# A change to a kernel

A Trainium2 kernel in raw Bass. Each change is traced through the code before it is run; then its result is given, and at the end why.

## The inputs

From the reference program:

~~~python
kernel_name = 'mk_adaln_attn_ffn_d2_seqx_r8_8de148'
~~~

The reference program's inputs, by name, type and shape:

~~~text
x: float32 [16, 128, 128]
cond_1024: float32 [16, 128]
L0_attn_key: float32 [256, 2, 128]
L0_attn_value: float32 [256, 2, 128]
L0_attn_in_proj_weight: float32 [384, 128]
L0_attn_out_weight: float32 [128, 128]
L0_cond2_weight_matrix: float32 [256, 128]
L0_cond2_W_proj: float32 [128, 128]
L0_cond2_b_proj: float32 [128]
L0_ffn_W_fc: float32 [512, 128]
L0_ffn_b_fc: float32 [512]
L0_ffn_A_fc: float32 [16, 128]
L0_ffn_B_fc: float32 [512, 16]
L0_ffn_W_proj: float32 [128, 512]
L0_ffn_b_proj: float32 [128]
L0_ffn_A_proj: float32 [16, 512]
L0_ffn_B_proj: float32 [128, 16]
L1_cond_Wx: float32 [128, 128]
L1_cond_Wh: float32 [128, 128]
L1_cond_b: float32 [128]
L1_attn_w_a: float32 [128, 128]
L1_attn_w_x: float32 [128, 128]
L1_attn_w_out: float32 [128, 64]
L1_attn_mat_v_real: float32 [64, 64]
L1_attn_mat_v_imag: float32 [64, 64]
L1_attn_last_hidden_real: float32 [64]
L1_attn_last_hidden_imag: float32 [64]
L1_cond2_Wxz: float32 [128, 128]
L1_cond2_bxz: float32 [128]
L1_cond2_Whz: float32 [128, 128]
L1_cond2_bhz: float32 [128]
L1_cond2_Wxr: float32 [128, 128]
L1_cond2_bxr: float32 [128]
L1_cond2_Whr: float32 [128, 128]
L1_cond2_bhr: float32 [128]
L1_cond2_Wxh: float32 [128, 128]
L1_cond2_bxh: float32 [128]
L1_cond2_Whh: float32 [128, 128]
L1_cond2_bhh: float32 [128]
L1_cond2_Whq: float32 [128, 128]
L1_cond2_bhq: float32 [128]
L1_ffn_Win: float32 [128, 64]
L1_ffn_bin_: float32 [64]
L1_ffn_W1: float32 [64, 16]
L1_ffn_b1: float32 [64, 16]
L1_ffn_W2: float32 [64, 16]
L1_ffn_b2: float32 [64]
L1_ffn_Wout: float32 [64, 128]
L1_ffn_bout: float32 [128]
~~~

## The kernel

This version passes the check below. Parts that the changes do not touch are left out, as marked.

~~~python
from contextlib import ExitStack
import numpy as np
import concourse.bass as bass
import concourse.mybir as mybir
F32 = mybir.dt.float32
F16 = mybir.dt.float16
BF16 = mybir.dt.bfloat16
I32 = mybir.dt.int32
ACT = mybir.ActivationFunctionType
ALU = mybir.AluOpType
AX = mybir.AxisListType
B, T, D = 16, 128, 128
TOK = B * T
NH, HD = 16, 8
F = 512
FB = F // 128
R = 16
NI = 64
NK = 8
CT = 8
CH = CT * B
NCH = T // CT
TILE = 512
NT = TOK // TILE
HB = B // 2
NEWTON_PER_CHUNK = 2
NEWTON_PER_TILE = (4, 3, 3, 0)
RSQRT_MAGIC = float(0x5f3759df)
RSQRT_STEPS = 3
QMAX = 127.0
ROUND = 12582912.0
def bc(ap, axis, n):
    v = ap.unsqueeze(axis)
    return v.to_broadcast(list(v.shape[:axis]) + [n] + list(v.shape[axis + 1:]))
def build(nc, d, out):
    with ExitStack() as ctx:
        def sb(name, shape, dt=F32):
            return ctx.enter_context(nc.sbuf_tensor(name, shape, dt))
        def sem(name):
            return ctx.enter_context(nc.semaphore(name))
        psum = ctx.enter_context(nc.psum_tensor("psum", [128, 8, 512], F32))
        bank = [psum[:, i, :] for i in range(8)]
        x_all = sb("x_all", [128, TOK])
        cond = sb("cond", [128, B])
        w_qkv = sb("w_qkv", [128, 3, 128])
        w_o = sb("w_o", [128, 128])
        ident = sb("ident", [128, 128])
        ones = sb("ones", [128, 128])
# ... lines 49 to 83 left out
        srec = sb("srec", [128, NT, TILE // B])
        qin = sb("qin", [128, 2, CH])
        q_par = sb("q_par", [128, 2, 2, CH])
        kbd = sb("kbd", [128, 2, CT, 8, 16])
        v_s = sb("v_s", [128, 2, 3, 128], BF16)
# ... lines 89 to 95 left out
        prec = sb("prec", [128, NH])
        pt_par = sb("pt_par", [128, 2, 2, CH])
        attn = sb("attn", [128, NH, HD])
        attn_t = sb("attn_t", [128, CH])
        xx = sb("xx", [128, 2, 128])
        dd = sb("dd", [128, 128])
# ... lines 102 to 160 left out
        hg_lo = sb("hg_lo", [128, B], F16)
        y_g = sb("y_g", [128, 2 * CH])
        s_ff = sb("s_ff", [128, 2 * CH])
        relu = sb("relu", [128, NK, 2 * CH])
        w2_d = sb("w2_d", [128, NK, 64])
        g_s = sb("g_s", [128, 2 * CH])
        ld_w, ld_u, ld_att, ld_ff, ld_v, ld_rec, ld_l1 = (
            sem(n) for n in ("ld_w", "ld_u", "ld_att", "ld_ff", "ld_v", "ld_rec", "ld_l1"))
# ... lines 169 to 176 left out
        (s_qin, s_qk, s_v, s_qpar, s_kbd, s_v1, s_v2, s_vs, s_vrep, s_vbd, s_sc, s_pmax, s_psub, s_exp, s_psum, s_prec,
         s_pt, s_ptb, s_pv, s_att, s_attt, s_attc, s_o, s_res) = (sem(n) for n in (
             "s_qin", "s_qk", "s_v", "s_qpar", "s_kbd", "s_v1", "s_v2", "s_vs", "s_vrep", "s_vbd", "s_sc", "s_pmax",
             "s_psub", "s_exp", "s_psum", "s_prec", "s_pt", "s_ptb", "s_pv", "s_att", "s_attt", "s_attc", "s_o",
             "s_res"))
        (n_t, n_d, n_x, n_ev) = (sem(n) for n in ("n_t", "n_d", "n_x", "n_ev"))
        (f_lg, f_lgc, f_fc, f_ge, f_pr, f_x) = (sem(n) for n in ("f_lg", "f_lgc", "f_fc", "f_ge", "f_pr", "f_x"))
# ... lines 184 to 196 left out
        def _(sp):
            def load_x(t):
                at = slice(TILE * t, TILE * t + TILE)
                sp.dma_start(x_all[:, at], d["x"][:, at]).then_inc(ld_x[t], 16)
            load_x(0)
            load_x(1)
            for dst, src in ((w_qkv[:, :, :], "w_qkv"), (kmask[:, :], "kmask"), (vmask[:, :], "vmask")):
                sp.dma_start(dst, d[src]).then_inc(ld_att, 16)
            for dst, src in ((ident[:, :], "ident"), (w_ff[:, :, :], "w_ff")):
                sp.dma_start(dst, d[src]).then_inc(ld_w, 16)
            for dst, src in ((rep_f[:, :, :], "rep"), (w_o[:, :], "w_o")):
                sp.dma_start(dst, d[src]).then_inc(ld_att, 16)
            load_x(2)
# ... lines 210 to 220 left out
            with sp.Fori(0, NCH // 2) as p:
                sp.wait_ge(q_x, 2 * p + 2)
                sp.dma_start(out[:, bass.ds(p * 2 * CH, 2 * CH)],
                             x_all[:, bass.ds(p * 2 * CH, 2 * CH)]).then_inc(stored, 16)
            sp.wait_ge(stored, 16 * (NCH // 2))
        W_LOADS, U_LOADS, ATT_LOADS, FF_LOADS, V_LOADS, L1_LOADS = 16 * 2, 16 * 3, 16 * 5, 16 * 3, 16 * 2, 16 * 18
# ... lines 227 to 258 left out
        ZEROS = 7
        NEWTONS = NEWTON_PER_CHUNK * NCH + sum(NEWTON_PER_TILE)
        def newtons_before(t):
            return NEWTON_PER_CHUNK * NCH + sum(NEWTON_PER_TILE[:t])
        def fc_psum(t, k):
            return bank[2 + k] if t == 0 else bank[2 + k % 2]
        def proj_psum(t):
            return bank[6] if t < NT - 1 else bank[7]
        FFN_AT = ({1: (2, 3), 2: (4, 5), 3: (6, 7)}, {5: (0, 1)})
        RELU_AT = ({0: (6,), 1: (7,)}, {4: (0, 1), 5: (2, 3), 6: (4, 5)})
        def gate(w, par):
            return bank[2 * par + w % 2][:, CH * (w // 2):CH * (w // 2) + CH]
        @block.tensor
        def _(pe):
            pe.wait_ge(zeros_set, 1)
            def cond_sum(t):
                pe.wait_ge(c_prod, t + 1)
                pe.matmul(bank[t][:, :], ones[:, :], prod[:, t, :], start=True, stop=True).then_inc(c_sum, 1)
            pe.wait_ge(ld_u, U_LOADS)
            pe.matmul(bank[5][:, 0:B], c2_w[:, 0, :], cond[:, :], start=True, stop=True).then_inc(u_1, 1)
            cond_sum(0)
            pe.wait_ge(u_g, 1)
            pe.matmul(bank[5][:, B:2 * B], c2_w[:, 1, :], u_c2[:, :], start=True, stop=True).then_inc(u_2, 1)
            pe.wait_ge(n_fro, 1)
            pe.matmul(bank[7][:, 0:1], ones[:, :], fro[:, 0:1], start=True, stop=True).then_inc(n_sum, 1)
            cond_sum(1)
            def low_rank():
                pe.wait_ge(ld_ff, FF_LOADS)
                pe.wait_ge(s_psub, NCH)
                pe.matmul(bank[2][:, :], a_ff[:, 0:128], b_ff[:, 0:F], start=True, stop=True).then_inc(w_lora, 1)
                for k in range(FB):
                    mm = pe.matmul(bank[3][:, 128 * k:128 * k + 128], a_ff[:, 128 + 128 * k:256 + 128 * k],
                                   b_ff[:, F:F + 128], start=True, stop=True)
                mm.then_inc(w_lora, 1)
            def newton_t(n):
                if isinstance(n, int) and n == 0:
                    pe.wait_ge(n_x0, 1)
                else:
                    pe.wait_ge(n_ev, n)
                pe.matmul(bank[7][:, 0:128], a_t[:, :], xx[:, 0, :], start=True, stop=True).then_inc(n_t, 1)
            def newton_x(n):
                pe.wait_ge(n_d, n + 1)
                pe.matmul(bank[7][:, 128:256], xx[:, 1, :], dd[:, :], start=True, stop=True)
                pe.matmul(bank[7][:, 256:384], dd[:, :], xx[:, 1, :], start=True, stop=True).then_inc(n_x, 1)
            def qk(c, par):
                pe.wait_ge(s_qin, c + 1)
                if not (isinstance(c, int) and c == 0):
                    pe.wait_ge(s_kbd, c)
                pe.matmul(bank[4][:, 0:128], w_qkv[:, 0, :], qin[:, par, :], start=True, stop=True)
                pe.matmul(bank[4][:, 128:256], w_qkv[:, 1, :], qin[:, par, :], start=True, stop=True).then_inc(s_qk, 1)
            def v_(c, par):
                if isinstance(c, int) and c == 0:
                    pe.wait_ge(u_w, 1)
                elif not (isinstance(c, int) and c == 1):
                    pe.wait_ge(s_ptb, 2 * c - 2)
                pe.matmul(bank[5][:, 256:384], qin[:, par, :], w_qkv[:, 2, :],
                          start=True, stop=True).then_inc(s_v, 1)
            def ff_logits(t):
                pe.wait_ge(s_res, NCH // NT * (t + 1))
                if t == 0:
                    pe.wait_ge(s_vbd, 2 * NCH)
                if t >= 1:
                    pe.wait_ge(f_lgc, t)
                pe.matmul(bank[0][:, :], c2_w[:, 2, :], x_all[:, TILE * t:TILE * t + TILE],
                          start=True, stop=True).then_inc(f_lg, 1)
            def attention(c, par, front, back, ahead, ahead2):
                n, odd, b = NEWTON_PER_CHUNK * c, 1 - par, c - 1
                if front:
                    pe.wait_ge(s_kbd, c + 1)
                    if back:
                        pe.wait_ge(s_vs, c + 1)
                if back:
                    pe.wait_ge(s_exp, c)
                    for h in range(2):
                        mm = pe.transpose(bank[5][:, 128 * h:128 * h + 128], probs[:, 8 * h:8 * h + 8, :], ident[:, :])
                    mm.then_inc(s_pt, 1)
                if front:
                    for g in range(4):
                        for h in range(2):
                            for o in range(2):
                                mm = pe.matmul(psum[32 * g:32 * g + 32, 2 + h, 0:128],
                                               q_par[64 * h:64 * h + 64, par, o, 32 * g:32 * g + 32],
                                               kbd[64 * h:64 * h + 64, par, 2 * g + o, :, :],
                                               start=(o == 0), stop=(o == 1))
                    mm.then_inc(s_sc, 1)
                if back:
                    newton_x(n - 1)
                if ahead:
                    qk(c + 1, odd)
                if not front:
                    low_rank()
                if front:
                    pe.wait_ge(s_vs, c + 1)
                    if back:
                        pe.wait_ge(s_vbd, 2 * c)
                    for pos in range(CT):
                        for part in range(3):
                            mm = pe.matmul(bank[pos // 4][:, 128 * (pos % 4):128 * (pos % 4) + 128],
                                           rep[:, pos, :], v_s[:, par, part, :],
                                           start=(part == 0), stop=(part == 2))
                        if pos % 4 == 3:
                            mm.then_inc(s_vrep, 1)
                        if pos == 3:
                            newton_t(n)
                if ahead:
                    v_(c + 1, odd)
                if back:
                    pe.wait_ge(s_ptb, 2 * c)
                    pe.wait_ge(s_vbd, 2 * c)
                if front:
                    newton_x(n)
                if back:
                    for g in range(4):
                        for h in range(2):
                            for o in range(2):
                                mm = pe.matmul(bank[6][32 * g:32 * g + 32, 64 * h:64 * h + 64],
                                               pt_par[:, o, h, 32 * g:32 * g + 32],
                                               vbd[:, odd, 2 * (2 * g + o) + h, :, :],
                                               start=(o == 0), stop=(o == 1))
                    mm.then_inc(s_pv, 1)
                if not front:
                    ff_logits(0)
                if front:
                    newton_t(n + 1)
                if back:
                    pe.wait_ge(s_att, c)
                    pe.transpose(bank[6][:, 128:256], attn[:, :, :], ident[:, :]).then_inc(s_attt, 1)
                if back:
                    pe.wait_ge(s_attc, c)
                    pe.matmul(bank[6][:, 256:384], w_o[:, :], attn_t[:, :], start=True, stop=True).then_inc(s_o, 1)
            pe.wait_ge(ld_att, ATT_LOADS)
            qk(0, 0)
            v_(0, 0)
            pe.wait_ge(ld_w, W_LOADS)
            pe.wait_ge(w_max, 1)
            pe.matmul(bank[6][0:2, 0:128], wmax[:, :], ident[:, :], start=True, stop=True).then_inc(w_row, 1)
            cond_sum(2)
            pe.wait_ge(w_diag, 1)
            pe.matmul(bank[6][:, 128:130], ones[0:2, :], wdiag[:, :], start=True, stop=True).then_inc(w_spread, 1)
            cond_sum(3)
            pe.wait_ge(zeros_set, ZEROS)
            pe.wait_ge(rep_set, 1)
            pe.wait_ge(c_sub, NT)
            run_attention(pe, attention)
            def ff_fc(t, k):
                pe.wait_ge(f_lgc, t + 1)
                if t >= 1:
                    pe.wait_ge(f_ge, FB * t + k - 1)
                pe.matmul(fc_psum(t, k)[:, :], w_eff[:, 0, 128 * k:128 * k + 128], logits[:, t % 2, :],
                          start=True, stop=True).then_inc(f_fc, 1)
            def ff_proj(t, k):
                if 1 <= t < NT - 1:
                    pe.wait_ge(f_x, t)
                pe.wait_ge(f_ge, FB * t + k + 1)
                mm = pe.matmul(proj_psum(t)[:, :], w_eff[:, 1, 128 * k:128 * k + 128], g_ff[:, t % 2, k, :],
                               start=(k == 0), stop=(k == FB - 1))
                if k == FB - 1:
                    mm.then_inc(f_pr, 1)
            def ff_step(t, j):
                n, newtons = newtons_before(t), NEWTON_PER_TILE[t] > 0
                if j == 0:
                    ff_logits(t)
                if 1 <= j <= FB:
                    ff_fc(t, j - 1)
                if j > FB:
                    ff_proj(t, j - FB - 1)
                if j == CT - 1:
                    ff_proj(t, FB - 1)
                if newtons and j in (0, 2, 4):
                    newton_t(n + j // 2)
                if newtons and j in (1, 3, 5):
                    newton_x(n + j // 2)
            pe.wait_ge(w_effs, 2)
            n = newtons_before(0)
            pe.wait_ge(f_lgc, 1)
            newton_t(n)
            ff_fc(0, 0)
            newton_x(n)
            ff_fc(0, 1)
            newton_t(n + 1)
            ff_fc(0, 2)
            newton_x(n + 1)
            ff_fc(0, 3)
            newton_t(n + 2)
            ff_proj(0, 0)
            ff_proj(0, 1)
            newton_x(n + 2)
            newton_t(n + 3)
            ff_proj(0, 2)
            ff_proj(0, 3)
            newton_x(n + 3)
            def out_weights():
                pe.wait_ge(n_ev, NEWTONS)
                for k in range(2):
                    mm = pe.matmul(bank[7][:, 128 * k:128 * k + 128], v_ri[:, k, :], w_out2[0:64, :],
                                   start=True, stop=True)
                mm.then_inc(o_mm, 1)
# ... lines 456 to 460 left out
            def bias(ps, w, first):
                for part in range(3):
                    pe.matmul(ps, b_s[:, part, w, :], ones_b[:, :], start=(first and part == 0), stop=False,
                              skip_group_check=True)
            def rnn_in(k, par):
                pe.matmul(bank[5][:, CH * par:CH * par + CH], w_rnn[:, :], x_all[:, bass.ds(k * CH, CH)],
                          start=True, stop=False, skip_group_check=True)
            def gate_x(w, par, c):
                pe.matmul(gate(w, par), w_gx[:, w, :], x_all[:, bass.ds(c * CH, CH)], start=False,
                          stop=False, skip_group_check=True)
            def four(ps, w, hi, lo, hi_ready, lo_ready, done):
                hi_ready()
                pe.matmul(ps, w_lo[:, w, :], hi, start=False, stop=False, skip_group_check=True)
                pe.matmul(ps, w_hi[:, w, :], hi, start=False, stop=False, skip_group_check=True)
                lo_ready()
                pe.matmul(ps, w_lo[:, w, :], lo, start=False, stop=False, skip_group_check=True)
                pe.matmul(ps, w_hi[:, w, :], lo, start=False, stop=True, skip_group_check=True).then_inc(done, 1)
            def nothing():
                pass
            def scan_ax(par, parts):
                for i in parts:
                    w, h = i // 2, i % 2
                    mm = pe.matmul(bank[4][64 * h:64 * h + 64, NI * w:NI * w + NI], w_ax[:, w, :],
                                   h_rnn[:, par, :, HB * h:HB * h + HB], start=True, stop=True)
                    if i == 7:
                        mm.then_inc(a_mm, 1)
            def scan_y(parts):
                for w in parts:
                    mm = pe.matmul(bank[6][:, 0:CH], g_out[:, w, :], s_all[:, w, :, :], start=(w == 0), stop=(w == 2))
                if 2 in parts:
                    mm.then_inc(y_mm, 1)
            def ffn_g(pair, kks):
                if kks:
                    pe.wait_ge(q_re, NK * pair + kks[-1] + 1)
                for kk in kks:
                    half = 64 * (kk % 2)
                    mm = pe.matmul(bank[7][half:half + 64, 0:2 * CH], w2_d[:, kk, :], relu[:, kk, :],
                                   start=(kk < 2), stop=(kk >= NK - 2))
                    if kk == NK - 1:
                        mm.then_inc(g_mm, 1)
            def tick(k, par, rnn, front, scan, gru, y_, ffn, pair):
                c1, c2, c3, c4 = k - 1, k - 2, k - 3, k - 4
                odd = 1 - par
                for j in range(CT):
                    if gru:
                        n = CT * c3 + j
                        start = isinstance(c3, int) and c3 == 0 and j == 0
                        cols = slice(B * j, B * j + B)
                        hi, lo = (c_hi, c_lo) if start else (hg_hi, hg_lo)
# ... lines 510 to 513 left out
                    if rnn:
                        m = CT * k + j
                        start = isinstance(k, int) and k == 0 and j == 0
                        hi, lo = (c_hi, c_lo) if start else (r_hi, r_lo)
                        four(bank[5][:, CH * par + B * j:CH * par + B * j + B], 0, hi[:, :], lo[:, :],
                             nothing if start else lambda: pe.wait_ge(r_h16, m),
                             nothing if start else lambda: pe.wait_ge(r_low, m), r_mm)
                    if isinstance(k, int) and k < NT - 1:
                        ff_step(k + 1, j)
                    if front and j == 0:
                        pe.wait_ge(r_h, CT * c1 + CT)
                        if not (isinstance(c1, int) and c1 == 0):
                            pe.wait_ge(u_cp, c1)
                        scan_ax(odd, range(4))
                    if y_ and j == 2:
                        pe.wait_ge(g_h, CT * c4 + CT)
                        pe.matmul(bank[6][:, CH * par:CH * par + CH], w_q[:, :], hg[:, par, :, :],
                                  start=True, stop=True).then_inc(y_pe, 1)
                    if scan and j == 3:
# ... lines 533 to 540 left out
                    if front and j == 7:
                        pe.wait_ge(a_xc, c1 + 1)
                        pe.wait_ge(a_roll, c1 + 1)
                        if isinstance(c1, int) and c1 == 0:
                            pe.wait_ge(v_inv, 4)
                        pe.matmul(bank[4][:, 256:384], vinv_r[:, :], xc[:, odd, 1:3, 0:CT, :],
# ... lines 547 to 552 left out
                    if scan and j == 4:
# ... lines 554 to 556 left out
                        pe.wait_ge(x_cp, 2 * c2 + 2)
                        if isinstance(c2, int) and c2 == 0:
                            pe.wait_ge(v_out, 6)
                        scan_y((0, 1))
# ... lines 561 to 563 left out
                    if ffn and par == 1 and j == 3:
                        pe.wait_ge(y_cp, c4 + 1)
                        if not (isinstance(pair, int) and pair == 0):
                            pe.wait_ge(q_x, 2 * pair)
                        pe.matmul(bank[7][:, 256:512], w_in[:, :], y_g[:, :], start=True, stop=True).then_inc(i_mm, 1)
# ... lines 569 to 573 left out
                    if front and j == 7:
                        pe.wait_ge(a_xn, c1 + 1)
                        pe.matmul(bank[4][:, 256:384], vinv_i[:, :], xc[:, odd, 0:2, 0:CT, :],
                                  start=False, stop=True).then_inc(u_mm, 1)
                    if j == 7 and rnn is True and not (isinstance(k, int) and k == NCH - 1):
                        pe.wait_ge(r_h16, CT * k + CT)
                        rnn_in(k + 1, odd)
                    if isinstance(k, int) and k == 1 and j == CT - 1:
                        out_weights()
            pe.wait_ge(f_x, 1)
# ... lines 584 to 586 left out
        def _(act):
# ... lines 588 to 594 left out
            def cond_exp(t):
                act.wait_ge(c_sub, t + 1)
                act.activation(wts[:, TILE * t:TILE * t + TILE], prod[:, t, :], ACT.Exp,
                               scale=float(D) ** -0.5).then_inc(c_exp, 1)
            def newton_ev(n):
                act.wait_ge(n_x, n + 1)
                act.activation(xx[:, :, :], bank[7][:, 128:384], ACT.Copy).then_inc(n_ev, 1)
            def q_parts(c, par):
                act.wait_ge(s_qk, c + 1)
                for o in range(2):
                    src = bank[4][:, 0:CH].rearrange("p (g o s) -> p g o s", g=4, o=2)[:, :, o, :]
                    dst = q_par[:, par, o, :].rearrange("p (g o s) -> p g o s", g=4, o=2)[:, :, o, :]
                    act.activation(dst, src, ACT.Copy).then_inc(s_qpar, 1)
            def k_heads(c, par, heads):
                for h in heads:
                    op = act.activation(kbd[:, par, :, h, :], bank[4][:, 128:256].rearrange("p (o s) -> p o s", o=CT),
                                        ACT.Copy, scale=kmask[:, h:h + 1])
                    if h == 7:
                        op.then_inc(s_kbd, 1)
            def attention(c, par, front, back, ahead, ahead2):
                n, odd = NEWTON_PER_CHUNK * c, 1 - par
                if back:
                    act.wait_ge(s_pt, c)
                    for o in range(2):
                        src = bank[5][:, 0:256].rearrange("p (h g o s) -> p h g o s", h=2, g=4, o=2)[:, :, :, o, :]
                        dst = pt_par[:, o, :, :].rearrange("p h (g o s) -> p h g o s", g=4, o=2)[:, :, :, o, :]
                        act.activation(dst, src, ACT.Copy).then_inc(s_ptb, 1)
                    newton_ev(n - 1)
                if front:
                    act.wait_ge(s_psub, c + 1)
                    if back:
                        act.wait_ge(s_psum, c)
                    act.activation(probs[:, :, :], pshift[:, :, :], ACT.Exp, scale=HD ** -0.5).then_inc(s_exp, 1)
                if ahead:
                    q_parts(c + 1, odd)
                    k_heads(c + 1, odd, range(4))
                if front:
                    newton_ev(n)
                if ahead:
                    k_heads(c + 1, odd, range(4, 8))
                if back:
                    act.wait_ge(s_attt, c)
                    act.activation(attn_t[:, :], bank[6][:, 128:256], ACT.Copy).then_inc(s_attc, 1)
            cond_exp(0)
            cond_exp(1)
# ... lines 640 to 648 left out
            def ff_gelu(t, k):
                act.wait_ge(f_fc, FB * t + k + 1)
                if t >= 2 and k == 0:
                    act.wait_ge(f_pr, t - 1)
                act.activation(g_ff[:, t % 2, k, :], fc_psum(t, k)[:, :], ACT.Gelu,
                               bias=bias_ff[:, k:k + 1]).then_inc(f_ge, 1)
# ... lines 655 to 663 left out
            def ff_step(t, j):
                if NEWTON_PER_TILE[t] and j in (2, 4, 6):
                    newton_ev(newtons_before(t) + j // 2 - 1)
                if 2 <= j < 2 + FB:
                    ff_gelu(t, j - 2)
            act.wait_ge(ld_l1, L1_LOADS)
            act.wait_ge(h0_set, 2)
            def square_step(c1, i):
                act.wait_ge(a_y, (RSQRT_STEPS + 1) * c1 + i + 1)
                act.activation(rsq_t[:, :, :], rsq[:, :, :], ACT.Square).then_inc(a_yy, 1)
            def tick(k, par, rnn, front, scan, gru, y_, ffn, pair):
                c1, c2, c3, c4 = k - 1, k - 2, k - 3, k - 4
                odd = 1 - par
                for j in range(CT):
                    cols = slice(B * j, B * j + B)
                    if isinstance(k, int) and k < NT - 1:
                        ff_step(k + 1, j)
                    if gru:
# ... lines 682 to 688 left out
                    if rnn:
                        m = CT * k + j
                        act.wait_ge(r_mm, m + 1)
                        ps = bank[5][:, CH * par + B * j:CH * par + B * j + B]
                        act.activation(h_rnn[:, par, j, :], ps, ACT.Tanh, bias=b_rnn[:, 0:1]).then_inc(r_h, 1)
                        act.activation(r_hi[:, :], ps, ACT.Tanh, bias=b_rnn[:, 0:1]).then_inc(r_h16, 1)
# ... lines 695 to 703 left out
                    if front and j == 6:
                        roll = xc[:, odd, :, 0, :]
                        if isinstance(c1, int) and c1 == 0:
                            act.activation(roll, h0_3[:, :].unsqueeze(2).to_broadcast([128, 3, HB]),
                                           ACT.Copy).then_inc(a_roll, 1)
# ... lines 709 to 720 left out
                    if y_ and j == 2:
                        act.wait_ge(y_pe, c4 + 1)
                        act.activation(y_g[:, CH * par:CH * par + CH], bank[6][:, CH * par:CH * par + CH],
                                       ACT.Identity, bias=b_q[:, 0:1]).then_inc(y_cp, 1)
                    if front and j == 7:
# ... lines 726 to 729 left out
                    if ffn and par == 0 and j == 4:
                        act.wait_ge(g_mm, pair + 1)
                        act.activation(g_s[:, :], bank[7][:, 0:2 * CH], ACT.Identity,
                                       bias=b2[:, 0:1]).then_inc(g_cp, 1)
                    if ffn and par == 1 and j == 4:
# ... lines 735 to 744 left out
        def _(dve):
            def weights_max():
                dve.wait_ge(w_abs, 1)
                dve.wait_ge(ld_w, W_LOADS)
                dve.tensor_reduce(wmax[:, :], wabs[:, :, :], AX.X, ALU.max).then_inc(w_max, 1)
            def weights_top():
                dve.wait_ge(w_row, 1)
                dve.tensor_reduce(wtop[:, :], bank[6][0:2, 0:128], AX.X, ALU.max).then_inc(w_top, 1)
                dve.wait_ge(w_top, 1)
                dve.tensor_scalar(wdiag[:, :], ident[0:2, 0:2], wtop[:, 0:1], None, ALU.mult).then_inc(w_diag, 1)
            def weights_scale():
# ... lines 756 to 758 left out
                dve.wait_ge(s_div, 1)
                dve.scalar_tensor_tensor(wrem[:, 1, :], wrem[:, 0, :], -QMAX - 1, top, ALU.mult, ALU.add).then_inc(s_div, 1)
                dve.wait_ge(s_div, 2)
                dve.tensor_tensor(wrem[:, 2, :], wrem[:, 1, :], wrem[:, 0, :], ALU.add).then_inc(s_div, 1)
                dve.wait_ge(s_div, 3)
                dve.scalar_tensor_tensor(wscale[:, :], wrem[:, 2, :], 1.0 / QMAX, wrem[:, 0, :],
                                         ALU.mult, ALU.add).then_inc(w_scale, 1)
                dve.wait_ge(w_scale, 1)
                dve.reciprocal(winv[:, :], wscale[:, :]).then_inc(s_div, 1)
                dve.wait_ge(s_div, 4)
            def weights_round():
                for k in range(2):
                    dve.tensor_scalar(wq[:, k, :], w_ff[:, k, :], winv[:, k:k + 1], None, ALU.mult).then_inc(w_quot, 1)
                dve.wait_ge(w_quot, 2)
                dve.tensor_scalar(wq2[:, :, :], wq[:, :, :], ROUND, ROUND, ALU.add, ALU.subtract).then_inc(q_setup, 1)
            def weights_error():
                dve.wait_ge(q_setup, 2)
                dve.tensor_scalar(wq[:, :, :], wq2[:, :, :], -QMAX - 1, QMAX, ALU.max, ALU.min).then_inc(q_setup, 1)
                dve.wait_ge(q_setup, 3)
                for k in range(2):
                    dve.scalar_tensor_tensor(wq2[:, k, :], wq[:, k, :], wscale[:, k:k + 1], w_ff[:, k, :],
                                             ALU.mult, ALU.subtract).then_inc(w_err, 1)
            def newton_norm():
                dve.wait_ge(ld_v, V_LOADS)
                dve.tensor_tensor(dd[:, :], a_n[:, :], a_n[:, :], ALU.mult).then_inc(n_sq, 1)
                dve.wait_ge(n_sq, 1)
                dve.tensor_reduce(fro[:, 0:1], dd[:, :], AX.X, ALU.add).then_inc(n_fro, 1)
                dve.tensor_scalar(a_n[0:64, 64:128], a_n[0:64, 64:128], -1.0, None, ALU.mult).then_inc(n_neg, 1)
                dve.tensor_scalar(a_t[64:128, 0:64], a_t[64:128, 0:64], -1.0, None, ALU.mult).then_inc(n_neg, 1)
            def by_b(ap):
                return ap.rearrange("p (t b) -> p t b", b=B)
            def cond_prod(t):
                dve.wait_ge(ld_x[t], 16)
                dve.tensor_tensor(by_b(prod[:, t, :]), by_b(x_all[:, TILE * t:TILE * t + TILE]),
                                  bc(cond[:, :], 1, TILE // B), ALU.mult).then_inc(c_prod, 1)
            def cond_shift(t):
                dve.wait_ge(c_sum, t + 1)
                dve.tensor_reduce(smax[:, t, :], by_b(bank[t][:, :]), AX.X, ALU.max).then_inc(c_max, 1)
                dve.wait_ge(c_max, t + 1)
                dve.tensor_tensor(by_b(prod[:, t, :]), by_b(bank[t][:, :]), bc(smax[:, t, :], 2, B),
                                  ALU.subtract).then_inc(c_sub, 1)
            def cond_norm(t):
                dve.wait_ge(c_exp, t + 1)
                wt = by_b(wts[:, TILE * t:TILE * t + TILE])
                dve.tensor_reduce(ssum[:, t, :], wt, AX.X, ALU.add).then_inc(c_tot, 1)
                dve.wait_ge(c_tot, t + 1)
                dve.reciprocal(srec[:, t, :], ssum[:, t, :]).then_inc(c_rec, 1)
                dve.wait_ge(c_rec, t + 1)
                dve.tensor_tensor(wt, wt, bc(srec[:, t, :], 2, B), ALU.mult).then_inc(c_wts, 1)
            def newton_d(n):
                dve.wait_ge(n_t, n + 1)
                dve.scalar_tensor_tensor(dd[:, :], bank[7][:, 0:128], -1.0, two_i[:, :],
                                         ALU.mult, ALU.add).then_inc(n_d, 1)
            def q_in(c, par):
                dve.tensor_tensor(qin[:, par, :], x_all[:, bass.ds(c * CH, CH)], wts[:, bass.ds(c * CH, CH)],
                                  ALU.mult).then_inc(s_qin, 1)
            def v_part(c, par, step):
                v = bank[5][:, 256:384]
                if step == 0:
                    dve.wait_ge(s_v, c + 1)
                    dve.tensor_copy(v_s[:, par, 0, :], v).then_inc(s_v1, 1)
                if step == 1:
                    dve.wait_ge(s_v1, 2 * c + 1)
                    dve.tensor_tensor(v_r1[:, :], v, v_s[:, par, 0, :], ALU.subtract).then_inc(s_v1, 1)
                if step == 2:
                    dve.wait_ge(s_v1, 2 * c + 2)
                    dve.tensor_copy(v_s[:, par, 1, :], v_r1[:, :]).then_inc(s_v2, 1)
                if step == 3:
                    dve.wait_ge(s_v2, c + 1)
                    dve.tensor_tensor(v_s[:, par, 2, :], v_r1[:, :], v_s[:, par, 1, :], ALU.subtract).then_inc(s_vs, 1)
            def attn_out(b):
                dve.wait_ge(s_prec, b + 1)
                dve.wait_ge(s_pv, b + 1)
                dve.tensor_tensor(attn[:, :, :], bank[6][:, 0:128].rearrange("p (h e) -> p h e", h=NH),
                                  bc(prec[:, :], 2, HD), ALU.mult).then_inc(s_att, 1)
            def v_heads(c, par, k):
                dve.wait_ge(s_vrep, 2 * c + k + 1)
                dve.tensor_tensor(vbd[:, par, 8 * k:8 * k + 8, :, :],
                                  bank[k][:, :].rearrange("p (o h e) -> p o h e", o=8, h=8),
                                  bc(bc(vmask[:, :], 1, 8), 3, 8), ALU.mult).then_inc(s_vbd, 1)
            def ff_in(t):
                dve.wait_ge(f_lg, t + 1)
                if t >= 2:
                    dve.wait_ge(f_fc, FB * (t - 1))
                dve.tensor_tensor(by_b(logits[:, t % 2, :]), by_b(bank[0][:, :]), bc(u_pr[:, :], 1, TILE // B),
                                  ALU.add).then_inc(f_lgc, 1)
            def attention(c, par, front, back, ahead, ahead2):
                n, odd = NEWTON_PER_CHUNK * c, 1 - par
                if back:
                    dve.wait_ge(s_exp, c)
                    dve.tensor_reduce(psumr[:, :], probs[:, :, :], AX.X, ALU.add).then_inc(s_psum, 1)
                if ahead2:
                    q_in(c + 2, par)
                if front:
                    dve.wait_ge(s_sc, c + 1)
                    sc = psum[:, 2:4, 0:128].rearrange("p k (h t) -> p k h t", h=8)
                    dve.tensor_reduce(pmax[:, :].rearrange("p (k h) -> p k h", k=2), sc, AX.X, ALU.max).then_inc(s_pmax, 1)
                if back:
                    dve.wait_ge(s_psum, c)
                    dve.reciprocal(prec[:, :], psumr[:, :]).then_inc(s_prec, 1)
                if front:
                    dve.wait_ge(s_pmax, c + 1)
                    dve.tensor_tensor(pshift[:, :, :].rearrange("p (k h) t -> p k h t", k=2), sc,
                                      bc(pmax[:, :].rearrange("p (k h) -> p k h", k=2), 3, 16),
                                      ALU.subtract).then_inc(s_psub, 1)
                    newton_d(n)
                    v_heads(c, par, 0)
                if ahead:
                    v_part(c + 1, odd, 0)
                if not front:
                    dve.wait_ge(q_setup, 4)
                    for k in range(2):
                        dve.wait_ge(w_lora, k + 1)
                        dve.scalar_tensor_tensor(w_eff[:, k, :], bank[2 + k][:, :], 2.0, wq[:, k, :],
                                                 ALU.mult, ALU.add).then_inc(w_effs, 1)
                if back:
                    attn_out(c - 1)
                if not front:
                    ff_in(0)
                if ahead:
                    v_part(c + 1, odd, 1)
                    v_part(c + 1, odd, 2)
                    v_part(c + 1, odd, 3)
                if front:
                    v_heads(c, par, 1)
                if back:
                    dve.wait_ge(s_o, c)
                    xc_ = x_all[:, bass.ds((c - 1) * CH, CH)]
                    dve.tensor_tensor(xc_, bank[6][:, 256:384], xc_, ALU.add).then_inc(s_res, 1)
                if front:
                    newton_d(n + 1)
                if isinstance(c, int) and 0 <= c < NT - 1:
                    cond_norm(c + 1)
                if isinstance(c, int) and c == NT - 2:
                    dve.wait_ge(c_wts, NT)
                if isinstance(c, int) and c == NCH - 3:
                    weights_round()
                if isinstance(c, int) and c == NCH - 2:
                    weights_error()
                if isinstance(c, int) and c == NCH - 1:
                    dve.wait_ge(w_err, 2)
                    dve.tensor_tensor(wq[:, :, :], w_ff[:, :, :], wq2[:, :, :], ALU.add).then_inc(q_setup, 1)
                if isinstance(c, int) and c == NCH - 2:
                    dve.tensor_copy(c_hi[:, :], cond[:, :]).then_inc(split_c, 1)
                    dve.wait_ge(split_c, 1)
                    dve.tensor_tensor(c_lo[:, :], cond[:, :], c_hi[:, :], ALU.subtract).then_inc(split_c, 1)
            dve.wait_ge(ld_u, U_LOADS)
            cond_prod(0)
            newton_norm()
            cond_prod(1)
            cond_shift(0)
            dve.wait_ge(u_2, 1)
            dve.tensor_copy(u_pr[:, :], bank[5][:, B:2 * B]).then_inc(u_w, 1)
            dve.wait_ge(n_sum, 1)
            dve.reciprocal(fro[:, 1:2], bank[7][:, 0:1]).then_inc(n_rec, 1)
            cond_shift(1)
            dve.wait_ge(n_rec, 1)
            dve.wait_ge(n_neg, 2)
            dve.tensor_scalar(xx[:, 0, :], a_t[:, :], fro[:, 1:2], 2.0, ALU.mult, ALU.mult)
            dve.tensor_scalar(xx[:, 1, :], a_n[:, :], fro[:, 1:2], 2.0, ALU.mult, ALU.mult).then_inc(n_x0, 1)
            cond_norm(0)
            dve.wait_ge(c_wts, 1)
            q_in(0, 0)
            q_in(1, 1)
            weights_max()
            cond_prod(2)
            weights_top()
            dve.tensor_scalar(two_i[:, :], ident[:, :], 2.0, None, ALU.mult).then_inc(q_setup, 1)
            dve.wait_ge(zeros_set, ZEROS)
            for step in range(4):
                v_part(0, 0, step)
            cond_prod(3)
            weights_scale()
            cond_shift(2)
            cond_shift(3)
            dve.wait_ge(ld_att, ATT_LOADS)
            dve.wait_ge(q_setup, 1)
            run_attention(dve, attention)
            def ff_out(t):
                dve.wait_ge(f_pr, t + 1)
                xt = x_all[:, TILE * t:TILE * t + TILE]
                dve.scalar_tensor_tensor(xt, proj_psum(t)[:, :], bias_ff[:, FB:FB + 1], xt,
                                         ALU.add, ALU.add).then_inc(f_x, 1)
            dve.wait_ge(ld_l1, L1_LOADS)
            dve.tensor_copy(h0_3[:, 1:3], h0_ri[:, :]).then_inc(h0_set, 1)
            dve.tensor_scalar(h0_3[:, 0:1], h0_ri[:, 1:2], -1.0, None, ALU.mult).then_inc(h0_set, 1)
            for i in range(NEWTON_PER_TILE[0]):
                newton_d(newtons_before(0) + i)
            ff_out(0)
            def ff_step(t, j):
                if j == 0 and t >= 2:
                    ff_out(t - 1)
                if j == 0:
                    ff_in(t)
                if NEWTON_PER_TILE[t] and j in (0, 2, 4):
                    newton_d(newtons_before(t) + j // 2)
            def inverse():
                dve.wait_ge(zeros_set, ZEROS)
                dve.wait_ge(n_ev, NEWTONS)
                dve.tensor_copy(vinv_r[0:64, 0:64], xx[0:64, 1, 0:64]).then_inc(v_inv, 1)
                dve.tensor_copy(vinv_r[64:128, 64:128], xx[64:128, 1, 64:128]).then_inc(v_inv, 1)
                dve.tensor_copy(vinv_i[0:64, 0:64], xx[0:64, 1, 64:128]).then_inc(v_inv, 1)
                dve.tensor_scalar(vinv_i[64:128, 64:128], xx[64:128, 1, 0:64], -1.0, None, ALU.mult).then_inc(v_inv, 1)
            def out_weights():
                dve.wait_ge(o_mm, 1)
                for h in range(2):
                    rows = slice(64 * h, 64 * h + 64)
                    dve.tensor_copy(g_out[rows, 0, :], bank[7][rows, 0:128]).then_inc(v_out, 1)
                    dve.tensor_scalar(g_out[rows, 1, :], bank[7][rows, 128:256], -1.0, None, ALU.mult).then_inc(v_out, 1)
                    dve.tensor_copy(g_out[rows, 2, :], w_out2[rows, :]).then_inc(v_out, 1)
            def magnitude(c1):
                dve.wait_ge(a_sq, c1 + 1)
                dve.tensor_tensor(mag[:, :, :], ax2[:, :, 0, :], ax2[:, :, 1, :], ALU.add).then_inc(a_mag, 1)
            def rsqrt_guess(c1):
                dve.wait_ge(a_mag, c1 + 1)
                dve.tensor_scalar(rsq[:, :, :].bitcast(I32), mag[:, :, :].bitcast(I32), -0.5, RSQRT_MAGIC,
                                  ALU.mult, ALU.add).then_inc(a_y, 1)
            def rsqrt_u(c1, i):
                dve.wait_ge(a_yy, RSQRT_STEPS * c1 + i + 1)
                dve.scalar_tensor_tensor(rsq_u[:, :, :], rsq_t[:, :, :], -0.5, mag[:, :, :],
                                         ALU.mult, ALU.mult).then_inc(a_myy, 1)
            def rsqrt_y(c1, i):
                dve.wait_ge(a_myy, RSQRT_STEPS * c1 + i + 1)
                dve.scalar_tensor_tensor(rsq[:, :, :], rsq_u[:, :, :], 1.5, rsq[:, :, :],
                                         ALU.add, ALU.mult).then_inc(a_y, 1)
            def scan_root(c1):
                dve.wait_ge(a_y, (RSQRT_STEPS + 1) * (c1 + 1))
                dve.tensor_tensor(root[:, :, :], mag[:, :, :], rsq[:, :, :], ALU.mult).then_inc(a_root, 1)
            def scan_inputs(c1, par):
                dve.wait_ge(a_root, c1 + 1)
                dve.wait_ge(a_cp, c1 + 1)
                dve.tensor_tensor(xc[:, par, 1:3, 1:CT + 1, :].rearrange("p c t b -> p c (t b)"), ax[:, 1, :, :],
                                  bc(root[:, 1, :], 1, 2), ALU.mult).then_inc(a_xc, 1)
            def a_denominator(c1):
                dve.wait_ge(a_mag, c1 + 1)
                dve.tensor_scalar(den_a[:, :], mag[:, 0, :], 1.0, None, ALU.add).then_inc(a_den, 1)
            def a_inverse(c1, half):
                dve.wait_ge(a_den, c1 + 1)
                at = slice(NI // 2 * half, NI // 2 * half + NI // 2)
                dve.reciprocal(inv_a[:, at], den_a[:, at]).then_inc(a_inv, 1)
            def gate_factor(c1):
                dve.wait_ge(a_inv, 2 * c1 + 2)
                dve.tensor_tensor(fac_a[:, :], root[:, 0, :], inv_a[:, :], ALU.mult).then_inc(a_fac, 1)
            def a_quads(c1, part):
                if part == 0:
                    dve.wait_ge(a_fac, c1 + 1)
                    dve.tensor_tensor(a4[:, :, 0:4:3], bc(ax[:, 0, 0, :], 2, 2), bc(fac_a[:, :], 2, 2), ALU.mult)
                else:
                    dve.tensor_tensor(a4[:, :, 2], ax[:, 0, 1, :], fac_a[:, :], ALU.mult)
                    dve.scalar_tensor_tensor(a4[:, :, 1], ax[:, 0, 1, :], -1.0, fac_a[:, :],
                                             ALU.mult, ALU.mult).then_inc(a_a4, 1)
            def scan_start(c2):
                dve.wait_ge(u_cp, c2 + 1)
                dve.tensor_tensor(s_w[:, :, :], s_end[:, :, :], u_first[:, :, :], ALU.add).then_inc(s_init, 1)
                dve.wait_ge(s_init, c2 + 1)
                dve.wait_ge(a_a4, c2 + 1)
            def scan_mul(c2, i):
                if i >= 1:
                    dve.wait_ge(s_red, CT * c2 + i)
                at = slice(HB * i, HB * i + HB)
                dve.tensor_tensor(m3[:, at, :, 0:2], a4[:, at, :].rearrange("p b (c k) -> p b c k", c=2),
                                  bc(s_w[:, :, :], 2, 2), ALU.mult).then_inc(s_m, 1)
            def scan_sum(c2, i):
                dve.wait_ge(s_m, CT * c2 + i + 1)
                at = slice(HB * i, HB * i + HB)
                if i < CT - 1:
                    dve.tensor_reduce(s_w[:, :, :], m3[:, at, :, :], AX.X, ALU.add).then_inc(s_red, 1)
                else:
                    dve.tensor_reduce(s_end[:, :, :], m3[:, at, :, 0:2], AX.X, ALU.add).then_inc(s_red, 1)
            def result(pair, half):
                dve.wait_ge(q_mm, pair + 1)
                at = bass.ds(pair * 2 * CH + half * CH, CH)
                dve.scalar_tensor_tensor(x_all[:, at], bank[7][:, 256 + CH * half:256 + CH * half + CH], b_y[:, 0:1],
                                         x_all[:, at], ALU.add, ALU.add).then_inc(q_x, 1)
            def scan_all(c2, h):
                dve.wait_ge(s_m, CT * c2 + CT)
                rows = slice(64 * h, 64 * h + 64)
                m = m3[rows, :, :, :].rearrange("p (t b) c k -> p k c t b", t=CT)
                dve.tensor_tensor(s_all[rows, 0:2, :, HB * h:HB * h + HB], m[:, 0], m[:, 1], ALU.add).then_inc(s_s, 1)
            def tick(k, par, rnn, front, scan, gru, y_, ffn, pair):
                c1, c2, c3, c4 = k - 1, k - 2, k - 3, k - 4
                odd = 1 - par
                for j in range(CT):
                    if gru:
                        n = CT * c3 + j
                        start = isinstance(c3, int) and c3 == 0 and j == 0
                        before = cond[:, :] if start else hg[:, odd, j - 1, :] if j else hg[:, par, CT - 1, :]
                        dve.wait_ge(g_rs, n + 1)
# ... lines 1047 to 1061 left out
                    if rnn:
                        m = CT * k + j
                        dve.wait_ge(r_h16, m + 1)
                        dve.tensor_tensor(r_lo[:, :], h_rnn[:, par, j, :], r_hi[:, :], ALU.subtract).then_inc(r_low, 1)
                    if isinstance(k, int) and k < NT - 1:
                        ff_step(k + 1, j)
                    if isinstance(k, int) and k == 1 and j == 6:
                        inverse()
                    if isinstance(k, int) and k == 2 and j == 0:
                        out_weights()
                    if isinstance(k, int) and k == NT - 1 and j == 0:
                        ff_out(NT - 1)
                    results = ffn and par == 1 and j == 0 and not (isinstance(pair, int) and pair == 0)
                    if scan and j in (0, 2):
                        scan_mul(c2, (0, 0, 5)[j])
# ... lines 1077 to 1099 left out
                    if gru:
                        dve.wait_ge(g_ps, n + 1)
                        dve.tensor_tensor(hg_hi[:, :], g_p[:, :], g_zh[:, :], ALU.add).then_inc(g_h16, 1)
                        dve.tensor_tensor(hg[:, odd, j, :], g_p[:, :], g_zh[:, :], ALU.add).then_inc(g_h, 1)
                    if scan and j in (0, 2):
                        scan_mul(c2, (1, 0, 6)[j])
# ... lines 1106 to 1131 left out
                    if scan and j == 5:
                        dve.wait_ge(y_mm, c2 + 1)
                        x1 = x_all[:, bass.ds(c2 * CH, CH)]
                        dve.tensor_tensor(x1, bank[6][:, 0:CH], x1, ALU.add).then_inc(x_1, 1)
                    if front and j == 5:
                        rsqrt_y(c1, 2)
                    if front and j == 6:
                        scan_inputs(c1, odd)
                    if front and j == 7:
                        a_quads(c1, 1)
                    if ffn and j == CT - 2 and isinstance(k, int) and k == NCH + 4:
                        result(pair, 0)
                        result(pair, 1)
            run_ticks(dve, tick)
def run_attention(eng, attention):
    def one(c):
        attention(c, c % 2, c < NCH, c >= 1, c + 1 < NCH, c + 2 < NCH)
    for c in range(NT - 1):
        one(c)
    with eng.Fori(1, NCH // 2 - 2) as i:
        attention(2 * i + 1, 1, True, True, True, True)
        attention(2 * i + 2, 0, True, True, True, True)
    for c in range(NCH - 3, NCH + 1):
        one(c)
def run_ticks(eng, tick):
    def one(k):
        tick(k, k % 2, k < NCH, 1 <= k <= NCH, 2 <= k <= NCH + 1, 3 <= k <= NCH + 2, 4 <= k <= NCH + 3,
             5 <= k <= NCH + 4, (k - 5) // 2)
    for k in range(7):
        one(k)
    with eng.Fori(1, NCH // 2 - 3) as i:
        tick(2 * i + 5, 1, True, True, True, True, True, True, i)
        tick(2 * i + 6, 0, True, True, True, True, True, True, i)
    for k in range(NCH - 1, NCH + 5):
        one(k)
def kernel(**inputs):
# ... lines 1168 to 1178 left out
    arrays = {
        "x": a["x"].transpose(2, 1, 0).reshape(D, TOK),
        "cond": a["cond_1024"].T,
        "w_qkv": a["L0_attn_in_proj_weight"].reshape(NH, 3, HD, D).transpose(3, 1, 0, 2).reshape(D, 3, D),
        "w_o": a["L0_attn_out_weight"].T,
        "ident": np.eye(128, dtype=f32),
        "kmask": (p[:, None] % 64 // HD == np.arange(8)).astype(f32),
# ... lines 1186 to 1217 left out
    d = {k: nc.dram_tensor("in_" + k, v.shape, mybir.dt.from_np(v.dtype), kind="ExternalInput").ap()
         for k, v in arrays.items()}
    out = nc.dram_tensor("out_t", (D, TOK), F32, kind="ExternalOutput").ap()
# ... lines 1221 to 1224 left out
~~~

## The check

Each version is built for the chip and then run in the instruction-level simulator with its race detector on. The run must end, and the outputs must be finite and agree with the reference within bounds. A version can fail by a data race, a semaphore race, a deadlock, NaN or inf, wrong values, a read of memory that it has not written, or a refusal by the build. The simulator fills memory that was never written with NaN and refuses most reads of bytes that still belong to an earlier tile. The race detector takes semaphore waits and drains, with what follows from them, as order. Queue order serves between TensorE's matmuls and transposes, except in the row-tile case below; on another engine it does not order a compute instruction's write after an earlier compute instruction's read, whatever the distance. It also counts as data races, when nothing orders them, two engines on one PSUM bank and 32-partition quadrant, reads included; two matmuls from different row tiles of one tiling mode into one bank and quadrant; and two Pool instructions in which different Q7 cores both read or both write the same 16 partitions, the cores being counted from each operand's start partition. A wait on an engine's compute instruction covers its earlier compute instructions. Most reads of SBUF or PSUM bytes last written under another tensor's name are refused, padding included.

## Change 1, to the kernel above

~~~diff
--- before.py
+++ after.py
@@ -321,6 +321,9 @@
                     pe.wait_ge(f_lgc, t)
                 pe.matmul(bank[0][:, :], c2_w[:, 2, :], x_all[:, TILE * t:TILE * t + TILE],
                           start=True, stop=True).then_inc(f_lg, 1)
+            def attn_o(b):
+                pe.wait_ge(s_attc, b + 1)
+                pe.matmul(bank[6][:, 256:384], w_o[:, :], attn_t[:, :], start=True, stop=True).then_inc(s_o, 1)
             def attention(c, par, front, back, ahead, ahead2):
                 n, odd, b = NEWTON_PER_CHUNK * c, 1 - par, c - 1
                 if front:
@@ -341,6 +344,8 @@
                                                kbd[64 * h:64 * h + 64, par, 2 * g + o, :, :],
                                                start=(o == 0), stop=(o == 1))
                     mm.then_inc(s_sc, 1)
+                if not (isinstance(c, int) and c < 2):
+                    attn_o(c - 2)
                 if back:
                     newton_x(n - 1)
                 if ahead:
@@ -367,6 +372,8 @@
                     pe.wait_ge(s_vbd, 2 * c)
                 if front:
                     newton_x(n)
+                if not front:
+                    pe.wait_ge(s_res, c - 1)
                 if back:
                     for g in range(4):
                         for h in range(2):
@@ -383,9 +390,8 @@
                 if back:
                     pe.wait_ge(s_att, c)
                     pe.transpose(bank[6][:, 128:256], attn[:, :, :], ident[:, :]).then_inc(s_attt, 1)
-                if back:
-                    pe.wait_ge(s_attc, c)
-                    pe.matmul(bank[6][:, 256:384], w_o[:, :], attn_t[:, :], start=True, stop=True).then_inc(s_o, 1)
+                if not front:
+                    attn_o(c - 1)
             pe.wait_ge(ld_att, ATT_LOADS)
             qk(0, 0)
             v_(0, 0)
@@ -831,6 +837,10 @@
                 dve.wait_ge(s_pv, b + 1)
                 dve.tensor_tensor(attn[:, :, :], bank[6][:, 0:128].rearrange("p (h e) -> p h e", h=NH),
                                   bc(prec[:, :], 2, HD), ALU.mult).then_inc(s_att, 1)
+            def residual(b):
+                dve.wait_ge(s_o, b + 1)
+                xb = x_all[:, bass.ds(b * CH, CH)]
+                dve.tensor_tensor(xb, bank[6][:, 256:384], xb, ALU.add).then_inc(s_res, 1)
             def v_heads(c, par, k):
                 dve.wait_ge(s_vrep, 2 * c + k + 1)
                 dve.tensor_tensor(vbd[:, par, 8 * k:8 * k + 8, :, :],
@@ -861,6 +871,9 @@
                     dve.tensor_tensor(pshift[:, :, :].rearrange("p (k h) t -> p k h t", k=2), sc,
                                       bc(pmax[:, :].rearrange("p (k h) -> p k h", k=2), 3, 16),
                                       ALU.subtract).then_inc(s_psub, 1)
+                if not (isinstance(c, int) and c < 2):
+                    residual(c - 2)
+                if front:
                     newton_d(n)
                     v_heads(c, par, 0)
                 if ahead:
@@ -881,10 +894,8 @@
                     v_part(c + 1, odd, 3)
                 if front:
                     v_heads(c, par, 1)
-                if back:
-                    dve.wait_ge(s_o, c)
-                    xc_ = x_all[:, bass.ds((c - 1) * CH, CH)]
-                    dve.tensor_tensor(xc_, bank[6][:, 256:384], xc_, ALU.add).then_inc(s_res, 1)
+                if not front:
+                    residual(c - 1)
                 if front:
                     newton_d(n + 1)
                 if isinstance(c, int) and 0 <= c < NT - 1:
~~~

### Trace

1. The hunks, in order.
 - PE, new `attn_o(b)`: waits `s_attc >= b+1`, then `bank[6][:, 256:384]` from `w_o` and `attn_t`, incrementing `s_o`.
 - PE `attention`: `attn_o(c - 2)` after the scores unless c is the int 0 or 1.
 - PE, `not front` only: `pe.wait_ge(s_res, c - 1)` before the pv matmuls.
 - PE, tail: the `s_attc` wait and projection for every back chunk are removed; `attn_o(c - 1)` stays only for `not front`.
 - DVE, new `residual(b)`: waits `s_o >= b+1`, adds `bank[6][:, 256:384]` into `x_all` chunk b, increments `s_res`.
 - DVE: `residual(c - 2)` between `s_psub` and `newton_d(n)`; the `if front` is split around it.
 - DVE, tail: the old residual becomes `residual(c - 1)` for `not front` only.

2. Counts and indices. `run_attention` runs c = 0, 1, 2, then Fori i = 1..61, giving c = 3..124, then 125..128. Chunk b = c-2 is handled at c = 2 (b=0), 3 (b=1, symbolic 2i-1), 124 (b=122) and 128 (b=126). The tail at c = 128 adds b = 127. That is 128 each of `s_o` and `s_res`, in rising order, with one incrementing engine each. The waits `b + 1` match the old values, and `ff_logits(3)` still finds `s_res >= 128`. The symbolic c makes `not (isinstance(c, int) and c < 2)` true in the loop, as wanted.

3. Does the moved matmul read the right `attn_t`? At PE c = 2, `attn_o(0)` waits `s_attc >= 1`, which ACT gives after copying `bank[6][:, 128:256]` at its c = 1. The next write of `attn_t`, at ACT c = 2, waits `s_attt >= 2`. That transpose is behind `attn_o(0)` on TensorE, and the wait covers earlier PE instructions. So the read precedes the overwrite; the same offsets hold at c = 60 and c = 128.

4. Bank 6, PE write against a reader. Before `attn_o(c-2)` the previous readers are DVE `attn_out(c-2)` and the ACT copy of b = c-2. `s_attc >= c-1` follows `s_attt >= c-1`, which follows `s_att >= c-1`, so both are finished.
 Residual(c-2), also a DVE reader, follows in DVE c. Can pv(c-1), written in PE c, meet it? Before pv, PE runs `newton_x(n)` with `pe.wait_ge(n_d, n + 1)`. The `newton_d(n)` it waits for is placed after `residual(c - 2)` on DVE, so the wait covers the residual. At c = 128 there is no `newton_d(n)`; there `pe.wait_ge(s_res, c - 1)` asks 127, which is residual(126). Both cases are ordered.

5. Bank 6, ACT against DVE. The ACT copy of b = c-1 waits `s_attt >= c`, itself behind `s_att >= c` from `attn_out(c-1)`, which DVE issues after residual(c-2). Residual(c-1), one trip later, waits `s_o >= c`, behind `s_attc >= c`. The two readers alternate by semaphore.

6. The accumulation bits. The Trainium skill's PSUM page says a first matmul clears bits across the whole bank on the quadrants it writes. Could `attn_o` with `start=True` break an open pv group? The pv pairs o = 0, 1 run consecutively inside one block, and `attn_o` sits before that block or after the transpose. No group in bank 6 is open then, and clearing leaves data in place.

7. What did the removed PE tail wait `s_attc >= c` cover for trip c+1? The scores there write banks 2 and 3, read by DVE psub(c): `pe.wait_ge(s_exp, c)` at the new trip implies that psub, since ACT's exp waits `s_psub`. The transposes write bank 5: ACT's reads are covered by the earlier `s_ptb` wait and DVE's by `s_vs`. `qk` on bank 4 waits `s_kbd`; the replication on banks 0 and 1 waits `s_vbd`; bank 7 keeps `n_ev` and `n_d`. Each has its own wait.

8. What did the removed DVE tail wait `s_o >= c` cover?
 - `attn`: `attn_out(c-1)` overwrites what the transpose of b = c-2 read. Residual(c-2) precedes it in DVE c and waits `s_o >= c-1`, behind that transpose.
 - `prec`: the reciprocal now comes before residual(c-2), and it overwrites what `attn_out(c-2)` read. Queue order does not serve on DVE. The line `dve.wait_ge(s_psum, c)` waits on a DVE instruction issued after `attn_out(c-2)`, so that earlier read is covered, including at c = 128 where no `s_sc` wait exists.
 - `pmax`: its write follows `s_exp >= c`, implying psub(c-1).
 - `qin[par]`: v_(c) was awaited through `s_v` in trip c-1.
 - `v_s[odd]`: the `s_vrep` waits cover PE's reads.
 - `vbd[par]`: `s_vrep >= 2c+1` comes from PE work after pv of the previous trip.
 - `dd`: `n_t >= n+1` comes after `newton_x(n-1)` on PE.
 Nothing is left uncovered.

9. Deadlock, middle trip c = 60. PE: scores, then `attn_o(58)` needing `s_attc >= 59`, from ACT c = 59 after PE's transpose of c = 59. DVE: psub, then residual(58) needing `s_o >= 59`, from the PE step just named. `newton_d(120)` then needs `newton_t(120)`, issued by PE after the first four replications, which need `s_vs >= 61` and `s_vbd >= 120` from DVE c = 59. No cycle.

10. Deadlock, c = 128. PE: transposes, `attn_o(126)`, `newton_x(255)` (its `n_d` is from DVE c = 127), `low_rank`, wait `s_res >= 127`, pv, `ff_logits(0)` (32), transpose, `attn_o(127)`. DVE: reciprocal, residual(126), the two `w_effs`, `attn_out(127)`, `ff_in(0)`, residual(127). ACT gives `s_attc` = 128 after `s_attt`. Each wait is fed by an earlier step.

11. After the loop, `ff_proj(0, 0)` writes bank 6 against residual(127). `f_lgc >= 1` does not cover it, as `ff_in(0)` comes first. But `newton_x(n)` with n = 256 precedes it on PE and waits `n_d >= 257`, a DVE instruction issued after residual(127). That closes it.

12. `x_all`. Residual(b) writes chunk b two trips after qk(b) and v_(b); q_in(c+2) reads another chunk. `ff_logits(0)` reads columns 0..511 while residual(127) writes 2032..2047. Operands are unchanged in kind, PSUM with SBUF on DVE and fp32 matmul, so they are legal. Lines 210 to 220 of SP and parts of the later tick are left out; the verdict does not rest on them.

13. The finding: no fault on the printed lines. The riskiest access is the residual's late read of bank 6 beside the next pv write, closed by `pe.wait_ge(n_d, n + 1)` in the loop and by `pe.wait_ge(s_res, c - 1)` at c = 128. The change is forecast to pass.

Verdict before the run: it passes the check (chance of passing: 92 in 100).

### Result

The version passed the check.

## Why change 1 passed

A near version failed with a data race:

~~~text
PsumBankConflict: PSUM bank conflict (core 0): DVE READ(psum) and the earlier PE WRITE(psum) both use PSUM bank 6, partitions 0-31, and nothing orders them: the earlier instruction is PE instruction #1104 and engine DVE is only synchronized with PE instructions through #1093.
Prior Instruction I-858 :  PE Matmult out=[dt.float32@psum_set+3136:[[4096, 32], [1, 64]]] in=[dt.float32@vbd_set+1216:[[2048, 128], [1, 64]], dt.float32@pt_par_set+384:[[512, 128], [1, 32]]] start_tensor_calc=False stop_tensor_calc=True tile_size=(128, 32) tile_position=(0, 0) 
[cut]
~~~

From that version to this one:

~~~diff
--- before.py
+++ after.py
@@ -373,4 +373,6 @@
                 if front:
                     newton_x(n)
+                if not front:
+                    pe.wait_ge(s_res, c - 1)
                 if back:
                     for g in range(4):
~~~

The weak place is the last trip. Moving the projection and residual back one trip lets residual(c-2) read bank 6 shortly before pv(c-1) writes it. While `front` holds, `newton_x(n)` waits `n_d >= n + 1` before pv, and that `newton_d(n)` stands after `residual(c - 2)` on DVE. The check's text says a wait on an engine's compute instruction covers its earlier compute instructions.

`NCH` is 16, so at c = 16 no `newton_d(n)` exists. There `pe.wait_ge(s_res, c - 1)` asks for 15, reached by residual(14).

The near version lacks only that line. In its message, vbd offset 1216 = 1024 + 3·64 and pt_par offset 384 give odd = 1, g = 0, h = 1, o = 1, which fits c = 16. After `attn_o(14)` come two `newton_x`, five `low_rank` and four pv matmuls, 11 in all, equal to #1104 minus #1093. The DVE read is therefore likely residual(14).

The deciding rule, two engines on one bank and quadrant, is in the check's text and the message. The PSUM page calls this a hardware error. Neither version has been run on a chip (not run). The other semaphores hold as steps 5 to 11 say, with the counts corrected below.

The trace in hindsight. Step 4 decided it: pv is held by `n_d` in the loop and by `s_res` on the last trip. False numbers run through the trace, which took the chunk count as 128; `NCH = T // CT` is 16.
- Step 2: "Fori i = 1..61" is 1..5; "3..124, then 125..128" is 3..12, then 13..16; "124 (b=122)" is 12 (b=10); "128 each" and "`s_res >= 128`" are 16.
- Steps 3 and 9: trip "c = 60" does not exist; the last c is 16.
- Steps 3, 4, 8, 10 and 13: "c = 128" is 16; 4's "asks 127" is 15.
- Step 10: "`newton_x(255)`" is 31; `s_res` "127" is 15; "(32)" is 4.
- Step 11: "n = 256" is 32 and "`n_d >= 257`" is 33. In steps 2, 4, 10, 11 and 12 the chunks called 126 and 127 are 14 and 15, and step 10's `s_attc` = 128 is 16.
- Step 12: "2032..2047" is 1920..2047; "two trips after" `qk(b)` is three for b = 1 to 14.

The conclusions survive the recount. The pass settles the simulator's doubts.

To carry over. When a PSUM read is moved a trip later in a software pipeline, check the final trip separately: a wait that covers the next write only under `front` is missing there. Compute the trip count from the constants first.
